# A change to a kernel

A Trainium2 kernel in raw Bass. Each change is traced through the code before it is run; then its result is given, and at the end why.

## The inputs

From the reference program:

~~~python
kernel_name = 'mk_cond_seq_d4_seqx_r4_3467d0'
~~~

The reference program's inputs, by name, type and shape:

~~~text
x: float32 [16, 256, 256]
cond_256: float32 [16, 64]
L0_cond_attn_gamma_w: float32 [256, 64]
L0_cond_attn_beta_w: float32 [256, 64]
L0_cond_W_q: float32 [256, 256]
L0_cond_W_k: float32 [256, 256]
L0_cond_W_v: float32 [256, 256]
L0_cond_W_o: float32 [256, 256]
L0_cond_attn_alpha_w: float32 [256, 64]
L0_cond_ffn_gamma_w: float32 [256, 64]
L0_cond_ffn_beta_w: float32 [256, 64]
L0_cond_gate_w: float32 [1024, 256]
L0_cond_hidden_w: float32 [1024, 256]
L0_cond_out_w: float32 [256, 1024]
L0_cond_out_b: float32 [256]
L0_cond_ffn_alpha_w: float32 [256, 64]
L1_cond_norm_w: float32 [256, 64]
L1_cond_up_w: float32 [2048, 256]
L1_cond_down_w: float32 [256, 1024]
L2_cond_Wd: float32 [128, 256]
L2_cond_bd: float32 [128]
L2_cond_Wu: float32 [256, 128]
L2_cond_bu: float32 [256]
L2_cond_Wdd: float32 [32768, 64]
L2_cond_bdd: float32 [32768]
L2_cond_Wdu: float32 [32768, 64]
L2_cond_bdu: float32 [32768]
L3_cond_weight: float32 [256]
L3_cond_bias: float32 [256]
L3_cond_lin_w: float32 [256, 64]
L3_cond_lin_b: float32 [256]
~~~

## The kernel

This version passes the check below. Parts that the changes do not touch are left out, as marked.

~~~python
from contextlib import ExitStack
import concourse.bass as bass
from concourse import mybir
F32 = mybir.dt.float32
F32R = mybir.dt.float32r
BF16 = mybir.dt.bfloat16
ALU = mybir.AluOpType
ACT = mybir.ActivationFunctionType
AX_X = mybir.AxisListType.X
P = 128
NB, T, D = 16, 256, 256
C = 64
DC = D // P
TT = T // P
H, DH = 16, 16
# ... lines 16 to 21 left out
SLOTS = 7
# ... lines 23 to 29 left out
class Batch:
    def __init__(self, i, off=0):
        self.i, self.off = i, off
    def of(self, mul, add=0):
        return self.i * mul + (self.off * mul + add)
    def follows(self):
        return not isinstance(self.i, int) or self.i + self.off > 0
class Count:
    def __init__(self, sem, per=1):
        self.sem, self.per = sem, per
    def at(self, batch, k=None, back=0):
        return batch.of(self.per, (self.per if k is None else k) - back * self.per)
# ... lines 42 to 45 left out
def build(nc, xT, condT, w_cond, w_qkvT, w_oT, w_ghT, w_outT, out_b, w_upT, w_downT,
          w_hyper, head_rows, adapt_w, adapt_b, bd, bu, ln_w, ln_b, lin_b, ident_in, out):
    with ExitStack() as ctx:
        def sb(name, shape, dt=F32, stack=ctx):
            return stack.enter_context(nc.sbuf_tensor(name, shape, dt))
        def sem(name, per=1):
            return Count(ctx.enter_context(nc.semaphore(name)), per)
        bank = [ctx.enter_context(nc.psum_tensor(f"bank{i}", [P, 512], F32)) for i in range(8)]
        def halves(i):
            return bank[i][:].rearrange("p (a n) -> p a n", a=2)
# ... lines 56 to 61 left out
        rows_of = sb("rows_of", [P, 2])
# ... lines 63 to 99 left out
        v_aug = sb("v_aug", [P, TT, H, 2 * DH])
        probs = sb("probs", [P, SLOTS, TT, T])
        qk_split = probs[:, 0:4].rearrange("p s k t -> p (s k t)").bitcast(F32R)\
            .rearrange("p (x t l n) -> p x t l n", x=2, t=2, l=2)
        neg_max = sb("neg_max", [P, TT, 2, NPAIR])
        den_raw = sb("den_raw", [P, T])
# ... lines 106 to 108 left out
        o_norm = sb("o_norm", [P, DC, T])
# ... lines 110 to 146 left out
               (w_ghT[P:D, :], gh_hi[:, 1, :], gh_lo[:, 1, :]),
               (w_outT.rearrange("(c p) n -> p c n", p=P), fo_hi[:].rearrange("p c n -> p (c n)"),
                fo_lo[:].rearrange("p c n -> p (c n)")),
               (w_upT[0:P, :], up_hi[:, 0, :], up_lo[:, 0, :]),
               (w_upT[P:D, :], up_hi[:, 1, :], up_lo[:, 1, :])]
        NRAW = len(raw)
        silu_g = sb("silu_g", [P, 2, T])
        act_f = sb("act_f", [P, 2, T])
        act_hi = sb("act_hi", [P, 3, T], F32R)
        act_lo = sb("act_lo", [P, 3, T], F32R)
        x2_new = sb("x2_new", [P, DC, T])
        sq3 = sb("sq3", [P, DC, T])
        h3_lo = sb("h3_lo", [P, DC, T], F32R)
        y3 = sb("y3", [P, TT])
        r3 = sb("r3", [P, TT])
        h3_hi = sb("h3_hi", [P, DC, T], F32R)
        x2 = sb("x2", [P, DC, T])
        gelu_g = sb("gelu_g", [P, 2, UW])
        act_u = sb("act_u", [P, TT, F])
        q_max = sb("q_max", [P, TT])
        q_part = sb("q_part", [P, TT, UC])
        q_clip = sb("q_clip", [P, TT])
        q_scale = sb("q_scale", [P, TT])
        q_back = sb("q_back", [P, TT])
        q_int = sb("q_int", [P, F], BF16)
        q_T = sb("q_T", [P, TT, FC, P], BF16)
        mlp_y = sb("mlp_y", [P, TT, D])
        x3 = sb("x3", [P, DC, T])
        adapt = sb("adapt", [P, 512])
        adapt_h = sb("adapt_h", [P, T])
        xc = sb("xc", [P, DC, T])
        sq4 = adapt[:].rearrange("p (c t) -> p c t", c=DC)
        y4 = sb("y4", [P, T])
        x_in_dma, x_res_dma = sem("x_in_dma", 32), sem("x_res_dma", 32)
        qk_dram_w, stack_dma = sem("qk_dram_w", 32), sem("stack_dma", 16 * 14)
        first_k_dma, x_ahead = sem("first_k_dma"), sem("x_ahead")
        max_dma = sem("max_dma", 32)
        par_f_dma, adapt_dma, out_dma = sem("par_f_dma", 16), sem("adapt_dma", 64), sem("out_dma", 16)
        n1_act, n1_pe, n1_dve = sem("n1_act", 3), sem("n1_pe"), sem("n1_dve", 6)
        n2_act, n2_pe, n2_dve, n2_hi = sem("n2_act", DC + 2), sem("n2_pe"), sem("n2_dve", 7), sem("n2_hi")
        n3_act, n3_pe, n3_dve, n3_hi, n3_lo = sem("n3_act", 3), sem("n3_pe"), sem("n3_dve", 4), sem("n3_hi", DC), sem("n3_lo", DC)
        n4_act, n4_pe, n4_dve = sem("n4_act", 2), sem("n4_pe", 2), sem("n4_dve", 5)
        q_mm, k_mm, v_mm = sem("q_mm"), sem("k_mm"), sem("v_mm", TT)
        qk_hi, qk_lo, v_ready = sem("qk_hi", 2), sem("qk_lo", 2), sem("v_ready", 2)
# ... lines 191 to 197 stand in the diff
        fo_mm, x2_dve = sem("fo_mm", FC), sem("x2_dve", DC)
        u_mm, u_gelu, u_dve = sem("u_mm", 8), sem("u_gelu", 8), sem("u_dve", 8)
        q_dve, qT_mm, qT_dve = sem("q_dve", 14), sem("qT_mm", 2), sem("qT_dve", 2)
        d_mm, y_dve, yT_mm, x3_dve, x2_cp = sem("d_mm", TT), sem("y_dve", 2), sem("yT_mm"), sem("x3_dve"), sem("x2_cp")
        adapt_w_ready, ad_mm, ad_h, au_mm, x4_dve = (sem("adapt_w_ready"), sem("ad_mm"), sem("ad_h"), sem("au_mm"),
                                                     sem("x4_dve", 2))
        y4_ln, x5_pool = sem("y4_ln"), sem("x5_pool", 4)
        t_qT, t_down, t_y, t_yT, t_x3, t_ad, t_adh, t_au, t_mean, t_xc, t_sq, t_var, t_ln, t_guess, t_mul = (
            sem(n) for n in ("t_qT", "t_down", "t_y", "t_yT", "t_x3", "t_ad", "t_adh", "t_au", "t_mean", "t_xc", "t_sq", "t_var",
                             "t_ln", "t_guess", "t_mul"))
        t_x4, t_newton, t_out = sem("t_x4", DC), sem("t_newton", 3), sem("t_out")
        t_part, t_out_dve = sem("t_part", TT * UC), sem("t_out_dve")
        TURN, DOWN = (0, 2), (1, 4)
        cond_in, cond_late, vec_in, small_in, qkv_in, wo_in = sem("cond_in"), sem("cond_late"), sem("vec_in"), sem("small_in"), sem("qkv_in"), sem("wo_in")
        raw_in = [sem(f"raw_in{i}") for i in range(NRAW)]
        down_in, cond_mm, cond_out, init_dma = sem("down_in"), sem("cond_mm"), sem("cond_out"), sem("init_dma")
        blank, consts, init_dve, init_pool = sem("blank"), sem("consts"), sem("init_dve"), sem("init_pool")
        par_ready = sem("par_ready")
        tanh_act, table, ternary, abs_mm = sem("tanh_act"), sem("table"), sem("ternary"), sem("abs_mm")
        w_hi, w_hi_dve, w_lo = sem("w_hi"), sem("w_hi_dve"), sem("w_lo")
        hyper_in = [sem(f"hyper_in{i}") for i in range(4)]
        hyper_late = [sem(f"hyper_late{i}") for i in range(2)]
        hyper_mm, hyper_ev, hyper_ev_dve = sem("hyper_mm"), sem("hyper_ev"), sem("hyper_ev_dve")
        hyper_out = [sem(f"hyper_out{i}") for i in range(4)]
        TABLE = 9 + 3 * DC
        EARLY = 6
        HYPER_DVE = (2, 12, 13)
        BESIDE = (1, 2, 4, 5, 7, 8)
        TERNARY = 4 + 3 * 4
        def rows(t):
            return t.rearrange("(c p) t -> p c t", p=P)
        def bat(b):
            return b.of(1)
        def batch_of(tensor, b):
            return tensor[bass.ds(bat(b), 1)].rearrange("o a b -> (o a) b")
        def cond_of(b, first, last):
            return cond_dram[:, bass.ds(bat(b), 1), first * DC:(last + 1) * DC].rearrange("p o k -> p (o k)")
        def hyper_load(eng, n):
            if n >= 4:
                eng.wait_ge(hyper_mm.sem, n - 3 if n < EARLY else n - 1)
            eng.dma_start(hyper[slot(n)][:], w_hyper[:, n * HYW:(n + 1) * HYW]).then_inc(landed(n)[0], 16)
        def hyper_store(eng, n):
            eng.dma_start(delta_dram[4 * n:4 * n + 4].rearrange("g r n -> (g r) n"), hyper_s[n % 4])\
                .then_inc(hyper_out[n % 4].sem, 16)
        def stack_k(eng, count):
            for a in range(2):
                even = slice(64 * a, 64 * a + 32, 2)
                odd = slice(64 * a + 1, 64 * a + 32, 2)
                third = slice(64 * a + 32, 64 * a + 64, 2)
                for rows_at, part in ((even, 0), (odd, 0), (third, 1)):
# ... lines 248 to 264 left out
        with nc.Block() as block:
            @block.sync
            def _(sp):
# ... lines 268 to 284 left out
                def stack_qk(b):
# ... lines 286 to 290 left out
                    for a in range(2):
                        even = slice(64 * a, 64 * a + 32, 2)
                        odd = slice(64 * a + 1, 64 * a + 32, 2)
                        third = slice(64 * a + 32, 64 * a + 64, 2)
                        for rows_at, part in ((even, 0), (odd, 1), (third, 0)):
# ... lines 296 to 413 left out
                for dst, src in ((ident, ident_in), (rows_of, head_rows), (bd_c, bd), (bu_c, bu), (adapt_base, adapt_w), (adapt_bias, adapt_b)):
# ... lines 415 to 428 left out
            def _(pool):
                def layer_out(b):
# ... lines 431 to 436 left out
                    for c in range(DC):
                        pool.tensor_scalar(xc[:, c, :], xc[:, c, :], neg_w2[:, c:c + 1], par_g[:, c:c + 1], ALU.mult, ALU.add)\
                            .then_inc(x5_pool.sem, 1)
                def sum_a(b):
                    pool.wait_ge(n1_act.sem, n1_act.at(b, 1))
                    pool.tensor_tensor(h1[:, 0, :], h1[:, 0, :], h1[:, 1, :], ALU.add).then_inc(n1_sum.sem, 1)
                def sum_g(b):
                    pool.wait_ge(n3_act.sem, n3_act.at(b, 1))
                    pool.tensor_tensor(sq3[:, 0, :], sq3[:, 0, :], sq3[:, 1, :], ALU.add).then_inc(n3_sum.sem, 1)
                def sum_x(b):
                    pool.wait_ge(x4_dve.sem, x4_dve.at(b))
                    pool.tensor_tensor(adapt_h[:], x3[:, 0, :], x3[:, 1, :], ALU.add).then_inc(n4_sum.sem, 1)
                def sum_square_x(b):
                    pool.wait_ge(n4_act.sem, n4_act.at(b, 1))
                    pool.tensor_tensor(sq4[:, 0, :], sq4[:, 0, :], sq4[:, 1, :], ALU.add).then_inc(n4_sum.sem, 1)
# ... lines 452 to 461 left out
                def run(a, f, g, nxt):
# ... lines 463 to 475 left out
                    if g:
# ... lines 477 to 481 left out
                        pool.tensor_tensor(adapt[:], adapt[:], adapt_base[:], ALU.add).then_inc(adapt_w_ready.sem, 1)
# ... lines 483 to 488 left out
                def adapter_weights(b):
                    pool.wait_ge(adapt_dma.sem, adapt_dma.at(b))
                    pool.tensor_tensor(adapt[:], adapt[:], adapt_base[:], ALU.add).then_inc(adapt_w_ready.sem, 1)
# ... lines 492 to 521 left out
            def _(pe):
# ... lines 523 to 535 left out
                def project_qk(b, only=(0, 1), second=False):
                    pe.wait_ge(n1_dve.sem, n1_dve.at(b))
                    if second:
# ... lines 539 to 541 left out
                    for x, done in ((0, q_mm), (1, k_mm)):
                        if x not in only:
                            continue
                        for t in range(2):
                            for c in range(DC):
                                mm = pe.matmul(halves(x)[:, t, :], w_qkv[:, c, x * D + t * P:x * D + (t + 1) * P], h1[:, c, :],
                                               start=(c == 0), stop=(c == DC - 1))
                        mm.then_inc(done.sem, 1)
                def project_v(b, t):
                    pe.wait_ge(n1_dve.sem, n1_dve.at(b))
                    if t == 0 and b.follows():
                        pe.wait_ge(o_dve.sem, o_dve.at(b, 5, back=1))
                    for c in range(DC):
                        mm = pe.matmul(halves(2)[:, t, :], h1[:, c, t * P:(t + 1) * P], w_qkv[:, c, 2 * D:3 * D],
                                       start=(c == 0), stop=(c == DC - 1))
                    mm.then_inc(v_mm.sem, 1)
                def max_scores(b, n):
                    pair, qt = n // 2, n % 2
                    if n == 0:
                        pe.wait_ge(stack_dma.sem, stack_dma.at(b, 16 * 8))
                        if starts(b):
                            pe.wait_ge(first_k_dma.sem, 16 * 6)
                    split = b if b.follows() else Batch(1)
                    if n == 0:
                        pe.wait_ge(qk_lo.sem, qk_lo.at(split, 1))
                    if n == 1:
                        pe.wait_ge(qk_lo.sem, qk_lo.at(split, 2))
                    if n == 2:
                        pe.wait_ge(v_ready.sem, v_ready.at(b))
                    if n >= 3:
                        pe.wait_ge(max_red.sem, max_red.at(b, n - 2))
                    pe.matmul(bank[n % 3][:], q_stack[:, pair, qt * P:(qt + 1) * P],
                              k_stack[:, 2 * pair:2 * pair + 2, :], start=True, stop=True).then_inc(max_mm.sem, 1)
                def max_turn(b):
                    pe.wait_ge(max_red.sem, max_red.at(b))
                    for t in range(TT):
                        mm = pe.transpose(bank[0][0:H, t * P:(t + 1) * P], neg_max[:, t].rearrange("p a m -> p (a m)"), ident[:])
                    mm.then_inc(max_t.sem, 1)
                def scores(b, h, nxt=None):
                    if h == 0:
                        pe.wait_ge(max_dma.sem, max_dma.at(b))
                        pe.wait_ge(max_row.sem, max_row.at(b))
                    if h >= 3 and h != 6:
                        pe.wait_ge(s_exp.sem, s_exp.at(b, h - (2 if h < 6 else 3)))
                    if h == 6 and nxt:
                        pe.wait_ge(n1_dve.sem, n1_dve.at(nxt, 4))
                    for k in range(TT):
                        mm = pe.matmul(halves(SCORE_BANKS[h])[:, k, :], k_stack[:, h, k * P:(k + 1) * P], q_stack[:, h // 2, :],
                                       start=True, stop=True)
                    mm.then_inc(s_mm.sem, 1)
                def attend(b, t):
                    pe.wait_ge(s_exp.sem, s_exp.at(b, 4 * t + 4))
                    pe.wait_ge(v_ready.sem, v_ready.at(b))
                    at = halves(2 + t // 2)
                    for k in range(TT):
                        for j in range(4):
                            mm = pe.matmul(at[32 * j:32 * j + 32, t % 2, :], v_aug[:, k, 4 * t + j, :], probs[:, (4 * t + j) % SLOTS, k, :],
                                           start=(k == 0), stop=(k == TT - 1), tile_position=(0, 32 * j))
                    mm.then_inc(pv_mm.sem, 1)
                def project(b):
                    pe.wait_ge(o_dve.sem, o_dve.at(b))
                    for m in range(DC):
                        for c in range(DC):
                            mm = pe.matmul(bank[WO_BANKS[m]][:, 0:T], w_o[:, c, m * P:(m + 1) * P], o_norm[:, c, :],
                                           start=(c == 0), stop=(c == DC - 1))
                        mm.then_inc(wo_mm.sem, 1)
                def norm_f(b):
                    if b.follows():
                        pe.wait_ge(g_dve.sem, g_dve.at(b, back=1))
                    for c in range(DC):
                        pe.wait_ge(n2_act.sem, n2_act.at(b, c + 1))
                        mm = pe.matmul(bank[4][:, 0:T], mean_w[:], h2[:, c, :], start=(c == 0), stop=(c == DC - 1))
                    mm.then_inc(n2_pe.sem, 1)
                def gate(b, c):
                    if c == 0:
                        pe.wait_ge(n2_dve.sem, n2_dve.at(b))
                        pe.wait_ge(n2_hi.sem, n2_hi.at(b))
                    if c >= 2:
                        pe.wait_ge(g_dve.sem, g_dve.at(b, c - 1))
                    at = halves(4 + c % 2)
                    for x in range(2):
                        n = 0
                        for w, h in ((gh_hi, h2_hi), (gh_lo, h2_hi), (gh_hi, h2_lo)):
                            for d in range(DC):
                                mm = pe.matmul(at[:, x, :], w[:, d, x * F + c * P:x * F + (c + 1) * P], h[:, d, :],
                                               start=(n == 0), stop=(n == 5))
                                n += 1
                    mm.then_inc(g_mm.sem, 1)
                def ffn_out(b, c):
                    pe.wait_ge(g_lo.sem, g_lo.at(b, c + 1))
                    if c == 0:
                        pe.wait_ge(x1_dve.sem, x1_dve.at(b))
                        if starts(b):
                            pe.wait_ge(w_lo.sem, 12)
                    for m in range(DC):
                        for n, (w, h) in enumerate(((fo_hi, act_hi), (fo_lo, act_hi), (fo_hi, act_lo))):
                            mm = pe.matmul(halves(3)[:, m, :], w[:, c, m * P:(m + 1) * P], h[:, c % 3, :],
                                           start=(c == 0 and m == 0 and n == 0), stop=(c == FC - 1 and n == 2),
                                           skip_group_check=True)
                    mm.then_inc(fo_mm.sem, 1)
                def drain_norm_g(b):
                    pe.wait_ge(n3_act.sem, n3_act.at(b, 1))
                    for t in range(TT):
                        for c in range(DC):
# ... lines 646 to 663 left out
                def up(b, n, last=False):
# ... lines 665 to 678 left out
                    for w, h in ((up_hi, h3_hi), (up_lo, h3_hi), (up_hi, h3_lo)):
                        for d in range(DC):
                            both = w[:, d, :].rearrange("p (x f) -> p x f", x=2)[:, :, c * UW:(c + 1) * UW]
                            mm = pe.matmul(halves(7 - n % 2), h[:, d, t * P:(t + 1) * P], both, start=(i == 0), stop=(i == 5))
# ... lines 683 to 692 left out
                def mlp_down(b, t):
                    pe.wait_ge(u_dve.sem, u_dve.at(b))
                    pe.wait_ge(qT_dve.sem, qT_dve.at(b, t + 1))
                    for c in range(FC):
                        mm = pe.matmul(halves(7)[:, t, :], q_T[:, t, c, :], down[:, c, :], start=(c == 0), stop=(c == FC - 1))
                    mm.then_inc(d_mm.sem, 1)
                def y_turn(b):
                    pe.wait_ge(y_dve.sem, y_dve.at(b))
                    for m in range(DC):
                        for t in range(TT):
                            mm = pe.transpose(halves(6)[:, m, t * P:(t + 1) * P], mlp_y[:, t, m * P:(m + 1) * P], ident[:])
# ... lines 704 to 710 left out
                def adapter_up(b):
                    pe.wait_ge(ad_h.sem, ad_h.at(b))
                    for m in range(DC):
                        mm = pe.matmul(halves(6)[:, m, :], adapt[:, 256 + m * P:256 + (m + 1) * P], adapt_h[:], start=True, stop=True)
# ... lines 715 to 938 left out
                project_qk(Batch(1), second=True)
                whole(pe, run, drain)
            @block.scalar
            def _(act):
                def square(dst, src, count):
                    act.activation(dst, src, ACT.Square).then_inc(count.sem, 1)
                def guess(y, bank_n, eps, count, b, k):
                    act.activation(y[:], bank[bank_n][:, 0:T], ACT.Ln, bias=eps).then_inc(count.sem, 1)
                    act.wait_ge(count.sem, count.at(b, k))
                    act.activation(y[:], y[:], ACT.Exp, scale=-0.5).then_inc(count.sem, 1)
                def square_a(b, x=x_in):
                    if x is x1:
                        act.wait_ge(x_ahead.sem, 16 * DC)
                    else:
                        act.wait_ge(x_in_dma.sem, x_in_dma.at(b, back=1))
                    act.wait_ge(v_mm.sem, v_mm.at(b, back=1))
                    square(h1[:], x[:], n1_act)
                def guess_a(b):
                    act.wait_ge(n1_pe.sem, n1_pe.at(b))
                    if b.follows():
                        act.wait_ge(n1_dve.sem, n1_dve.at(b, back=1))
                    guess(y1, 4, eps_rms, n1_act, b, 2)
                def split_qk(b, second=False):
                    if second:
                        act.wait_ge(qk_dram_w.sem, qk_dram_w.at(b, back=1))
                    elif b.follows():
                        act.wait_ge(pv_mm.sem, pv_mm.at(b, back=1))
                    for x, done in ((0, q_mm), (1, k_mm)):
                        act.wait_ge(done.sem, done.at(b))
                        act.activation(qk_split[:, x, :, 0, :], halves(x), ACT.Copy).then_inc(qk_hi.sem, 1)
                def copy_v(b):
                    act.wait_ge(v_mm.sem, v_mm.at(b))
                    to = v_aug[:].rearrange("p k h w -> p (k h) w").rearrange("p (c a j) w -> p c a j w", a=2, j=4)
                    at = bank[2][:].rearrange("p (c a j r) -> p c a j r", a=2, j=4, r=DH)
                    for a in range(2):
                        act.activation(to[:, :, a, :, DH * a:DH * (a + 1)], at[:, :, a], ACT.Copy).then_inc(v_ready.sem, 1)
                def max_row_out(b):
                    act.wait_ge(max_t.sem, max_t.at(b))
                    if b.follows():
                        act.wait_ge(max_dma.sem, max_dma.at(b, back=1))
                    act.activation(max_rows, bank[0][0:H, 0:T], ACT.Copy).then_inc(max_row.sem, 1)
                def exps(b, h):
                    act.wait_ge(s_mm.sem, s_mm.at(b, h + 1))
                    if h == 0:
                        act.wait_ge(qk_dram_w.sem, qk_dram_w.at(b if b.follows() else Batch(1)))
# ... lines 984 to 989 stand in the diff
                    act.wait_ge(den_act.sem, den_act.at(b, 2 * u + 1))
                    act.activation(den_y[:], den_y[:], ACT.Exp, scale=-1.0).then_inc(den_act.sem, 1)
                def square_f(b):
                    if b.follows():
                        act.wait_ge(n2_hi.sem, n2_hi.at(b, back=1))
                        act.wait_ge(n2_dve.sem, n2_dve.at(b, back=1))
                    for c in range(DC):
                        act.wait_ge(x1_dve.sem, x1_dve.at(b, c + 1))
                        square(h2[:, c, :], x1[:, c, :], n2_act)
                def guess_f(b):
                    act.wait_ge(n2_pe.sem, n2_pe.at(b))
                    guess(y2, 4, eps_rms, n2_act, b, DC + 1)
                def hi_f(b):
                    act.wait_ge(n2_dve.sem, n2_dve.at(b, 6))
                    if b.follows():
                        act.wait_ge(g_mm.sem, g_mm.at(b, back=1))
                    act.activation(h2_hi[:], h2[:], ACT.Copy).then_inc(n2_hi.sem, 1)
                def bias_x1(b):
                    act.wait_ge(n2_dve.sem, n2_dve.at(b, 4))
                    act.wait_ge(par_f_dma.sem, par_f_dma.at(b))
                    for c in range(DC):
                        act.activation(x1[:, c, :], x1[:, c, :], ACT.Identity, bias=par_f[:, 1, c:c + 1]).then_inc(x1_bias.sem, 1)
                def silu(b, c):
                    act.wait_ge(g_mm.sem, g_mm.at(b, c + 1))
                    if b.follows() or c > 1:
                        act.wait_ge(g_dve.sem, g_dve.at(b, c - 1))
                    act.activation(silu_g[:, c % 2, :], halves(4 + c % 2)[:, 0, :], ACT.Silu).then_inc(g_silu.sem, 1)
                def act_high(b, c):
                    act.wait_ge(g_dve.sem, g_dve.at(b, c + 1))
                    if b.follows() or c > 2:
                        act.wait_ge(fo_mm.sem, fo_mm.at(b, c - 2))
                    act.activation(act_hi[:, c % 3, :], act_f[:, c % 2, :], ACT.Copy).then_inc(g_hi.sem, 1)
                def square_g(b):
                    act.wait_ge(x2_dve.sem, x2_dve.at(b))
                    if b.follows():
                        act.wait_ge(n3_pe.sem, n3_pe.at(b, back=1))
                    square(sq3[:], x2_new[:], n3_act)
                def guess_g(b, at=7):
                    act.wait_ge(n3_pe.sem, n3_pe.at(b))
                    if b.follows():
                        act.wait_ge(n3_dve.sem, n3_dve.at(b, back=1))
                    act.activation(y3[:], bank[at][:, 0:TT], ACT.Ln, bias=eps_rms).then_inc(n3_act.sem, 1)
                    act.wait_ge(n3_act.sem, n3_act.at(b, 2))
                    act.activation(y3[:], y3[:], ACT.Exp, scale=-0.5).then_inc(n3_act.sem, 1)
                def keep_x2(b):
# ... lines 1035 to 1037 left out
                    act.activation(x2[:], x2_new[:], ACT.Copy).then_inc(x2_cp.sem, 1)
                def hi_g(b, c):
# ... lines 1040 to 1043 left out
                    act.activation(h3_hi[:, c, :], x2_new[:, c, :], ACT.Copy, scale=par_f[:, 2, c:c + 1]).then_inc(n3_hi.sem, 1)
                def gelu(b, n):
# ... lines 1046 to 1051 left out
                    act.activation(gelu_g[:, n % 2, :], halves(7 - n % 2)[:, 1, :], ACT.Gelu, scale=r3[:, t:t + 1])\
# ... lines 1053 to 1056 left out
                def guess_x(b):
# ... lines 1058 to 1062 left out
                    act.activation(y4[:], y4[:], ACT.Exp, scale=-0.5).then_inc(n4_act.sem, 1)
                def hyper_out_piece(n):
# ... lines 1065 to 1067 left out
                    act.activation(hyper_s[n % 4], bank[6 + n % 2][:], ACT.Copy, scale=0.1).then_inc(hyper_ev.sem, 1)
# ... lines 1069 to 1072 left out
                    if len(src.shape) == 3:
                        dst = dst.rearrange("p (c n) -> p c n", n=D)
                    act.dma_start(dst, src).then_inc(raw_in[n].sem, 16)
                def high_part(n):
                    act.wait_ge(raw_in[n].sem, 16)
                    if n >= 3:
                        act.wait_ge(cond_mm.sem, 2)
                        act.wait_ge(ternary.sem, TERNARY)
                    act.activation(raw[n][1], w_raw[:, n, :], ACT.Copy).then_inc(w_hi.sem, 1)
                def run(a, f, g, nxt):
                    if f:
                        act.preload_act_table_set("silu_and_others")
                    for c in range(FC + 1):
                        if a and c == FC:
                            max_row_out(a)
                        if f and c >= 1:
                            act_high(f, c - 1)
                        if f and c < FC:
                            silu(f, c)
                        if nxt and f and c == 1:
                            square_a(nxt)
                        if f and c == 2:
                            bias_x1(f)
                        if starts(f) and c in (2, 4):
                            high_part(2 + c // 2)
                        if starts(f) and c == 0:
                            raw_load(4)
                        if starts(f) and c in BESIDE[:5]:
                            hyper_out_piece(EARLY + BESIDE.index(c))
                    act.preload_act_table_set("natural_log_exp_and_others")
                    if nxt and f:
                        guess_a(nxt)
                    if starts(f):
                        hyper_out_piece(11)
                    if starts(a):
                        hyper_out_piece(0)
                        hyper_out_piece(1)
                        high_part(0)
                        act.wait_ge(max_dma.sem, max_dma.at(a))
                        raw_load(2)
                    for t in range(4):
                        for h in range(4 * t, 4 * t + 4):
                            if a:
# ... lines 1116 to 1121 stand in the diff
                            hi_g(f, c)
                    if a:
                        den_guess(a, 1)
                    if nxt and f:
                        split_qk(nxt)
                    if starts(f):
                        hyper_out_piece(14)
                        hyper_out_piece(15)
                    if starts(a):
                        hyper_out_piece(3)
                        hyper_out_piece(4)
                        high_part(2)
                    if g:
                        square_x(g)
                    if a:
                        square_f(a)
                    if f:
                        guess_g(f)
                    if g:
                        guess_x(g)
                    if a:
                        guess_f(a)
                    if starts(a):
                        act.wait_ge(stack_dma.sem, stack_dma.at(nxt, 16 * 8))
                        raw_load(3)
                    if starts(f):
                        for s in range(4):
                            act.wait_ge(hyper_out[s].sem, 16 * NHY // 4)
                    if f:
                        act.preload_act_table_set("gelu_and_others")
                    for n in range(8):
                        if f:
                            gelu(f, n)
                        if nxt and n == 1:
                            copy_v(nxt)
                        if f and n == 3:
                            keep_x2(f)
                        if a and n == 2:
                            hi_f(a)
                    if starts(a):
                        hyper_out_piece(5)
                def tail_square(t):
                    act.wait_ge(t_xc.sem, t + 1)
                    act.activation(h2[:, :, half(t)], xc[:, :, half(t)], ACT.Square).then_inc(t_sq.sem, 1)
                def tail_guess(t):
# ... lines 1167 to 1169 left out
                    act.activation(y4[:, half(t)], y4[:, half(t)], ACT.Exp, scale=-0.5).then_inc(t_guess.sem, 1)
                def tail_out(t):
                    act.wait_ge(t_mul.sem, t + 1)
                    act.activation(xc[:, 0, half(t)], xc[:, 0, half(t)], ACT.Identity, bias=par_g[:, 0:1],
                                   scale=neg_w2[:, 0:1]).then_inc(t_out.sem, 1)
# ... lines 1175 to 1217 left out
                                   bias=lin_b_c[:, c:c + 1]).then_inc(tanh_act.sem, 1)
                act.preload_act_table_set("natural_log_exp_and_others")
                split_qk(Batch(1), second=True)
                act.wait_ge(stack_dma.sem, stack_dma.at(Batch(0), 16 * 8))
                act.wait_ge(first_k_dma.sem, 16 * 6)
                raw_load(0)
                raw_load(1)
                whole(act, run, drain)
            @block.vector
            def _(dve):
                def newton(b, y, n, eps, count, k, to=None):
                    v = bank[n][:, 0:T]
                    dve.scalar_tensor_tensor(v, v, eps, y[:], ALU.add, ALU.mult).then_inc(count.sem, 1)
                    dve.wait_ge(count.sem, count.at(b, k + 1))
                    dve.tensor_tensor(v, v, y[:], ALU.mult).then_inc(count.sem, 1)
                    dve.wait_ge(count.sem, count.at(b, k + 2))
                    to = y[:] if to is None else to
                    dve.scalar_tensor_tensor(to, v, 3.0, y[:], ALU.subtract, ALU.mult).then_inc(count.sem, 1)
                    dve.wait_ge(count.sem, count.at(b, k + 3))
                def wide(y):
                    return y.rearrange("p (o t) -> p o t", o=1).broadcast_to([P, DC, T])
                def norm_a(b, x=x_in):
                    dve.wait_ge(n1_act.sem, n1_act.at(b))
                    newton(b, y1, 4, EPS_RMS, n1_dve, 0, to=bank[4][:, 0:T])
                    dve.tensor_tensor(h1[:], x[:], wide(bank[4][:, 0:T]), ALU.mult).then_inc(n1_dve.sem, 1)
                def scaled_a(b):
                    dve.wait_ge(n1_dve.sem, n1_dve.at(b, 4))
                    for c in range(DC):
                        dve.tensor_scalar(h1[:, c, :], h1[:, c, :], par_a1[:, 0, c:c + 1], par_a1[:, 1, c:c + 1],
                                          ALU.mult, ALU.add).then_inc(n1_dve.sem, 1)
                def low_qk(b, only=(0, 1)):
                    for x in only:
                        dve.wait_ge(qk_hi.sem, qk_hi.at(b, x + 1))
                        dve.tensor_tensor(qk_split[:, x, :, 1, :], halves(x), qk_split[:, x, :, 0, :].bitcast(F32), ALU.subtract)\
                            .then_inc(qk_lo.sem, 1)
                def row_max(b, n):
                    pair, qt = n // 2, n % 2
                    dve.wait_ge(max_mm.sem, max_mm.at(b, n + 1))
                    if n == 0:
                        if b.follows():
                            dve.wait_ge(max_t.sem, max_t.at(b, back=1))
                    dve.tensor_reduce(neg_max[:, qt, :, pair:pair + 1].rearrange("p a o -> p (a o)"), halves(n % 3), AX_X, ALU.max,
                                      negate=True).then_inc(max_red.sem, 1)
                def normalise(b, u, between=None):
                    k = 8 * u
                    even, odd = rows_of[:, 0:1], rows_of[:, 1:2]
                    tile, num = halves(2 + u), o_norm[:, u, :]
                    dve.wait_ge(pv_mm.sem, pv_mm.at(b, 2 * u + 2))
                    if u == 1:
                        dve.wait_ge(o_dve.sem, o_dve.at(b, 8))
# ... lines 1268 to 1282 stand in the diff
                    k, num = 8 * u, o_norm[:, u, :]
                    dve.wait_ge(den_act.sem, den_act.at(b, 2 * u + 2))
                    dve.wait_ge(o_dve.sem, o_dve.at(b, k + 5))
                    dve.tensor_tensor(den_x[:], den[:], den_y[:], ALU.mult).then_inc(o_dve.sem, 1)
                    dve.wait_ge(o_dve.sem, o_dve.at(b, k + 6))
                    dve.scalar_tensor_tensor(den_x[:], den_x[:], 2.0, den_y[:], ALU.subtract, ALU.mult).then_inc(o_dve.sem, 1)
                    dve.wait_ge(o_dve.sem, o_dve.at(b, k + 7))
                    dve.tensor_tensor(num, num, den_x[:], ALU.mult).then_inc(o_dve.sem, 1)
                def residual_1(b, chunks=range(DC)):
                    dve.wait_ge(x_res_dma.sem, x_res_dma.at(b))
                    if b.follows():
                        dve.wait_ge(x2_dve.sem, x2_dve.at(b, back=1))
                    for c in chunks:
                        dve.wait_ge(wo_mm.sem, wo_mm.at(b, c + 1))
                        dve.scalar_tensor_tensor(x1[:, c, :], bank[WO_BANKS[c]][:, 0:T], par_a2[:, 0, c:c + 1], x_res[:, c, :],
                                                 ALU.mult, ALU.add).then_inc(x1_dve.sem, 1)
                def norm_f(b):
                    dve.wait_ge(n2_act.sem, n2_act.at(b))
                    newton(b, y2, 4, EPS_RMS, n2_dve, 0, to=bank[4][:, 0:T])
                def scaled_f(b):
                    dve.tensor_tensor(h2[:], x1[:], wide(bank[4][:, 0:T]), ALU.mult).then_inc(n2_dve.sem, 1)
                    dve.wait_ge(n2_dve.sem, n2_dve.at(b, 4))
                    for c in range(DC):
                        dve.tensor_scalar(h2[:, c, :], h2[:, c, :], par_a2[:, 1, c:c + 1], par_a2[:, 2, c:c + 1],
                                          ALU.mult, ALU.add).then_inc(n2_dve.sem, 1)
                def low_f(b):
                    dve.wait_ge(n2_hi.sem, n2_hi.at(b))
                    if b.follows():
                        dve.wait_ge(g_mm.sem, g_mm.at(b, back=1))
                    dve.tensor_tensor(h2_lo[:], h2[:], h2_hi[:].bitcast(F32), ALU.subtract).then_inc(n2_dve.sem, 1)
                def gated(b, c):
                    dve.wait_ge(g_silu.sem, g_silu.at(b, c + 1))
                    if b.follows() or c > 1:
                        dve.wait_ge(g_lo.sem, g_lo.at(b, c - 1))
                    dve.tensor_tensor(act_f[:, c % 2, :], halves(4 + c % 2)[:, 1, :], silu_g[:, c % 2, :], ALU.mult)\
                        .then_inc(g_dve.sem, 1)
                def residual_2(b):
                    dve.wait_ge(fo_mm.sem, fo_mm.at(b))
                    dve.wait_ge(par_f_dma.sem, par_f_dma.at(b))
                    if b.follows():
                        dve.wait_ge(x2_cp.sem, x2_cp.at(b, back=1))
                        dve.wait_ge(n3_lo.sem, n3_lo.at(b, back=1))
                    dve.wait_ge(x1_bias.sem, x1_bias.at(b))
                    for c in range(DC):
                        dve.scalar_tensor_tensor(x2_new[:, c, :], halves(3)[:, c, :], par_f[:, 0, c:c + 1], x1[:, c, :],
                                                 ALU.mult, ALU.add).then_inc(x2_dve.sem, 1)
                def norm_g(b, at=7):
                    v = bank[at][:, 0:TT]
                    dve.wait_ge(n3_act.sem, n3_act.at(b))
                    dve.scalar_tensor_tensor(v, v, EPS_RMS, y3[:], ALU.add, ALU.mult).then_inc(n3_dve.sem, 1)
# ... lines 1333 to 1345 left out
                def gated_u(b, n):
# ... lines 1347 to 1350 left out
                    dve.tensor_tensor(act_u[:, t, c * UW:(c + 1) * UW], halves(7 - n % 2)[:, 0, :], gelu_g[:, n % 2, :],
# ... lines 1352 to 1368 left out
                def quantise_round(b, t):
                    m, k = slice(t, t + 1), 7 * t
                    dve.wait_ge(q_dve.sem, q_dve.at(b, k + 5))
                    dve.tensor_scalar(act_u[:, t], act_u[:, t], q_scale[:, m], MAGIC, ALU.mult, ALU.add).then_inc(q_dve.sem, 1)
# ... lines 1373 to 1386 left out
                def scaled_y(b):
# ... lines 1388 to 1390 left out
                    for t in range(TT):
                        dve.tensor_scalar(mlp_y[:, t, :], halves(7)[:, t, :], q_back[:, t:t + 1], None, ALU.mult)\
                            .then_inc(y_dve.sem, 1)
                def residual_3(b):
# ... lines 1395 to 1398 left out
                    dve.tensor_tensor(x3[:], halves(6), x2[:], ALU.add).then_inc(x3_dve.sem, 1)
                def relu(b):
# ... lines 1401 to 1403 left out
                    dve.tensor_scalar(adapt_h[:], bank[7][:, 0:T], bd_c[:], 0.0, ALU.add, ALU.max).then_inc(ad_h.sem, 1)
                def residual_4(b):
                    dve.wait_ge(au_mm.sem, au_mm.at(b))
                    for c in range(DC):
                        dve.scalar_tensor_tensor(x3[:, c, :], halves(6)[:, c, :], bu_c[:, c:c + 1], x3[:, c, :], ALU.add, ALU.add)\
# ... lines 1409 to 1424 left out
                def ternary_down():
# ... lines 1426 to 1434 left out
                    for n in range(4):
                        part = slice(512 * n, 512 * (n + 1))
                        dve.wait_ge(ternary.sem, 4 + 3 * n)
                        dve.tensor_scalar(w_part[:], w_down[:, part], w_rec, MAGIC, ALU.mult, ALU.add).then_inc(ternary.sem, 1)
# ... lines 1439 to 1521 left out
                def tail_out(t):
                    dve.wait_ge(t_mul.sem, t + 1)
                    dve.tensor_scalar(xc[:, 1, half(t)], xc[:, 1, half(t)], neg_w2[:, 1:2], par_g[:, 1:2], ALU.mult, ALU.add)\
# ... lines 1525 to 1532 left out
                def tail_x3(t):
                    dve.wait_ge(t_yT.sem, t + 1)
                    dve.tensor_tensor(x3[:, :, half(t)], bank[TURN[t]][:, 0:D].rearrange("p (c n) -> p c n", n=P),
                                      x2_new[:, :, half(t)], ALU.add).then_inc(t_x3.sem, 1)
                def tail_relu(t):
                    dve.wait_ge(t_ad.sem, t + 1)
                    dve.tensor_scalar(adapt_h[:, half(t)], bank[DOWN[t]][:, 0:P], bd_c[:], 0.0, ALU.add, ALU.max)\
                        .then_inc(t_adh.sem, 1)
                def tail_x4(t):
                    dve.wait_ge(t_au.sem, t + 1)
                    for c in range(DC):
                        dve.scalar_tensor_tensor(x3[:, c, half(t)], bank[TURN[t]][:, c * P:(c + 1) * P], bu_c[:, c:c + 1],
                                                 x3[:, c, half(t)], ALU.add, ALU.add).then_inc(t_x4.sem, 1)
# ... lines 1546 to 1552 left out
                def tail_norm(t):
                    v, y = bank[TURN[t]][:, 0:P], y4[:, half(t)]
                    dve.wait_ge(t_guess.sem, t + 1)
                    dve.scalar_tensor_tensor(v, v, EPS_LN, y, ALU.add, ALU.mult).then_inc(t_newton.sem, 1)
# ... lines 1557 to 1622 left out
                dve.memset(v_aug[:], 1.0).then_inc(init_dve.sem, 1)
                dve.wait_ge(consts.sem, 4)
                first = bank[3][:, 0:4 * NB].rearrange("p (m c b) -> p m c b", m=2, c=DC)
# ... lines 1626 to 1628 left out
                dve.tensor_scalar(par[:, A_GAMMA], first[:, 0], -0.5, None, ALU.mult).then_inc(table.sem, 1)
                dve.tensor_copy(par[:, A_BETA], first[:, 1]).then_inc(table.sem, 1)
# ... lines 1631 to 1638 left out
                dve.tensor_reduce(w_abs, w_down, AX_X, ALU.add, apply_absolute_value=True).then_inc(ternary.sem, 1)
# ... lines 1640 to 1648 left out
                dve.tensor_scalar(par[:, L1_SCALE], src[:, 6], 1.0, None, ALU.add).then_inc(table.sem, 1)
                dve.tensor_copy(par[:, F_ALPHA], src[:, 5]).then_inc(table.sem, 1)
                for c in range(DC):
                    dve.tensor_scalar(tanh_t[:, c, :], tanh_t[:, c, :], ln_b_c[:, c:c + 1], ln_w_c[:, c:c + 1],
                                      ALU.add, ALU.mult).then_inc(table.sem, 1)
                dve.wait_ge(table.sem, 7 + DC)
                for c in range(DC):
                    dve.tensor_scalar(par[:, ALPHA_B, c, :], par[:, F_ALPHA, c, :], out_b_c[:, c:c + 1], None,
                                      ALU.mult).then_inc(table.sem, 1)
                    dve.tensor_scalar(par[:, OFFSET, c, :], tanh_t[:, c, :], ln_b_c[:, c:c + 1], None, ALU.add)\
# ... lines 1659 to 1663 left out
                dve.scalar_tensor_tensor(adapt_base[:], adapt_bias[:], 0.1, adapt_base[:], ALU.mult, ALU.add)\
# ... lines 1665 to 1711 left out
~~~

## The check

Each version is built for the chip and then run in the instruction-level simulator with its race detector on. The run must end, and the outputs must be finite and agree with the reference within bounds. A version can fail by a data race, a semaphore race, a deadlock, NaN or inf, wrong values, a read of memory that it has not written, or a refusal by the build. The simulator fills memory that was never written with NaN and refuses most reads of bytes that still belong to an earlier tile.

## Change 1, to the kernel above

~~~diff
--- before.py
+++ after.py
@@ -191,7 +191,7 @@
         max_mm, max_red = sem("max_mm", 16), sem("max_red", 16)
         max_t, max_row = sem("max_t"), sem("max_row")
         s_mm, s_exp, pv_mm = sem("s_mm", 16), sem("s_exp", 16), sem("pv_mm", 4)
-        den_act, o_dve = sem("den_act", 4), sem("o_dve", 16)
+        den_act, o_dve, o_act = sem("den_act", 4), sem("o_dve", 16), sem("o_act", 2)
         n1_sum, n3_sum, n4_sum = sem("n1_sum"), sem("n3_sum"), sem("n4_sum", 2)
         wo_mm, x1_dve, x1_bias = sem("wo_mm", DC), sem("x1_dve", 2), sem("x1_bias", DC)
         g_mm, g_silu, g_dve, g_hi, g_lo = (sem(n, FC) for n in ("g_mm", "g_silu", "g_dve", "g_hi", "g_lo"))
@@ -984,6 +984,14 @@
                     if h >= SLOTS:
                         act.wait_ge(pv_mm.sem, pv_mm.at(b, (h - SLOTS) // 4 + 1))
                     act.activation(probs[:, h % SLOTS], halves(SCORE_BANKS[h]), ACT.Exp, scale=float(H / D) ** 0.5).then_inc(s_exp.sem, 1)
+                def masked(b):
+                    tile = halves(3)[:, 0, :]
+                    act.wait_ge(pv_mm.sem, pv_mm.at(b, 3))
+                    act.wait_ge(o_dve.sem, o_dve.at(b, 3))
+                    act.activation(den_raw[:], tile, ACT.Copy, scale=rows_of[:, 1:2]).then_inc(o_act.sem, 1)
+                    if b.follows():
+                        act.wait_ge(wo_mm.sem, wo_mm.at(b, back=1))
+                    act.activation(o_norm[:, 1, :], tile, ACT.Copy, scale=rows_of[:, 0:1]).then_inc(o_act.sem, 1)
                 def den_guess(b, u):
                     act.wait_ge(o_dve.sem, o_dve.at(b, 8 * u + 3))
                     act.activation(den_y[:], den[:], ACT.Ln).then_inc(den_act.sem, 1)
@@ -1116,6 +1124,8 @@
                                 if h == H - 1:
                                     den_guess(a, 0)
                                 exps(a, h)
+                    if a:
+                        masked(a)
                     if f:
                         square_g(f)
                         for c in range(DC):
@@ -1268,15 +1278,23 @@
                     if u == 0 and b.follows():
                         dve.wait_ge(wo_mm.sem, wo_mm.at(b, back=1))
                         dve.wait_ge(o_dve.sem, o_dve.at(b, back=1))
-                    dve.tensor_scalar(den_raw[:], tile[:, 0, :], odd, None, ALU.mult).then_inc(o_dve.sem, 1)
-                    dve.wait_ge(o_dve.sem, o_dve.at(b, k + 1))
-                    dve.scalar_tensor_tensor(den_raw[:], tile[:, 1, :], even, den_raw[:], ALU.mult, ALU.add).then_inc(o_dve.sem, 1)
+                    if u == 0:
+                        dve.tensor_scalar(den_raw[:], tile[:, 0, :], odd, None, ALU.mult).then_inc(o_dve.sem, 1)
+                        dve.wait_ge(o_dve.sem, o_dve.at(b, k + 1))
+                    else:
+                        dve.wait_ge(o_act.sem, o_act.at(b, 1))
+                    dve.scalar_tensor_tensor(den_raw[:], tile[:, 1, :], even, den_raw[:], ALU.mult, ALU.add)\
+                        .then_inc(o_dve.sem, 1 if u == 0 else 2)
                     dve.wait_ge(o_dve.sem, o_dve.at(b, k + 2))
                     dve.tensor_copy(idle, eps_rms)
                     dve.stream_shuffle(den[:], den_raw[:], [(DH + i) % 32 for i in range(32)]).then_inc(o_dve.sem, 1)
-                    dve.tensor_scalar(num, tile[:, 0, :], even, None, ALU.mult).then_inc(o_dve.sem, 1)
-                    dve.wait_ge(o_dve.sem, o_dve.at(b, k + 4))
-                    dve.scalar_tensor_tensor(num, tile[:, 1, :], odd, num, ALU.mult, ALU.add).then_inc(o_dve.sem, 1)
+                    if u == 0:
+                        dve.tensor_scalar(num, tile[:, 0, :], even, None, ALU.mult).then_inc(o_dve.sem, 1)
+                        dve.wait_ge(o_dve.sem, o_dve.at(b, k + 4))
+                    else:
+                        dve.wait_ge(o_act.sem, o_act.at(b, 2))
+                    dve.scalar_tensor_tensor(num, tile[:, 1, :], odd, num, ALU.mult, ALU.add)\
+                        .then_inc(o_dve.sem, 1 if u == 0 else 2)
                     if between:
                         relu(between)
                 def normalised(b, u):
~~~

### Trace

1. The hunks in order.
 - Semaphores: adds `o_act`, per 2.
 - New ACT function `masked(b)`: reads `halves(3)[:, 0, :]` (PSUM bank 3) twice with `rows_of` scales, writes `den_raw` and `o_norm[:, 1, :]`, and increments `o_act` twice. It waits on `pv_mm` 3, `o_dve` 3 and, for a following batch, `wo_mm` back 1.
 - ACT `run`: calls `masked(a)` after the score loop, before `square_g(f)`.
 - DVE `normalise`: for u == 1 the two `tensor_scalar` operations on `tile[:, 0, :]` become waits on `o_act` 1 and 2, and the two following fused operations increment `o_dve` by 2.

2. Semaphore totals. For u = 0, `o_dve` gets 1+1+1+1+1 in `normalise` and 3 in `normalised`, which is 8. For u = 1 it gets 2 (value 10), 1 (11), 2 (13), then 14, 15, 16. The waits at k+2 = 10, k+5 = 13, k+6 = 14 and k+7 = 15 all match. The removed k+1 and k+4 waits leave with the operations they followed. Nothing printed waits for 9 or 12, and `den_guess(b, 1)` waits for 11. `o_act` gets 2 per batch, matching `sem("o_act", 2)`, from one engine in one order. The counts hold.

3. Are the operands legal and written? ACT may read PSUM and SBUF and may write SBUF. A Copy with a [P, 1] scale already stands in `hi_g`. `rows_of` is loaded by an initial DMA, and the DVE reads it in `normalise(b, 0)`. ACT's wait for `o_dve` 3 comes after the first two of those DVE reads, so that load is ordered before ACT too. The bank half is written by `attend(b, 2)`: `halves(2 + 2 // 2)` is bank 3, index `t % 2` = 0, with four 32-row outputs filling 128 partitions. `pv_mm` 3 covers it.

4. Could `den_raw` be overwritten too early? Its last u = 0 reader is the shuffle, whose increment makes `o_dve` 3, and ACT waits `o_dve.at(b, 3)`. In batch 0 the value is 3, in batch 5 it is 83. The DVE fused operation then waits `o_act` 1 (batch 5: 11) before reading `den_raw`. Both directions are ordered.

5. Could `o_norm[:, 1, :]` be overwritten too early? Its old reader is `project(b-1)`, and `wo_mm.at(b, back=1)` covers both of its chunks. The old DVE writes of batch b-1 precede `o_dve.at(b, 3)`. The DVE waits `o_act` 2 before it accumulates into `num`. `project(b)` waits for the full `o_dve`. That tile is safe.

6. Can the new waits form a cycle? `masked` needs `attend(b, 2)`, which needs `s_exp` 12. ACT has issued all sixteen exponentials by then. It also needs `o_dve` 3, which `den_guess(a, 0)` already required before `exps(a, 15)`. Neither depends on `o_act`. The DVE needs ACT only to reach `masked`, with no printed ACT wait between `exps(a, 15)` and it. The order of PE and DVE calls in their `run` functions is left out, but no cycle appears in print.

7. Later writers of bank 3. `ffn_out(b, 0)` waits `x1_dve.at(b)`, which needs `wo_mm`, hence full `o_dve`, hence `o_act` 2. The bank's later reuse is ordered after both ACT reads.

8. What else touches bank 3 while ACT reads? `attend(b, 3)` is `at = halves(2 + 3 // 2)`, again bank 3, index 1. It waits `s_exp.at(b, 4 * 3 + 4)`, which is 16, and `v_ready`. `masked` waits `pv_mm.at(b, 3)`, not 4. For batch 0: `exps(a, 15)` raises `s_exp` to 16. PE is then free to start eight matmuls into `bank3[:, 256:512]`. ACT, next on its own queue, needs `pv_mm` ≥ 3 and `o_dve` ≥ 3. The second was met before `exps(a, 15)`, and the first needs only `attend(0, 2)`, released by `s_exp` 12. PE therefore writes bank 3 on all four quadrants while ACT reads bank 3 on all 128 partitions.

9. Does any line order the two? `attend(b, 3)` waits on nothing that `masked` increments: `o_act` is awaited only in the DVE's `normalise`. `masked` waits on no increment of `attend(b, 3)`, which is `pv_mm` 4. The `wo_mm` wait concerns the previous batch. The bytes are disjoint, columns 0:256 against 256:512, so values alone would not show it. But the Trainium skill's PSUM page says a TensorE write and a ScalarE read in one bank and quadrant collide even at disjoint columns, and that guarding must go by bank. The old code read bank 3 only after `pv_mm.at(b, 2 * u + 2)`, which is 4 for u = 1, so it had no such overlap.

10. A second pair. After `o_act` 1 and `pv_mm` 4 the DVE runs `scalar_tensor_tensor(den_raw[:], tile[:, 1, :], ...)` on bank 3. ACT's second activation of `masked` reads bank 3 in the same stretch, since only `o_act` 1 has been awaited. The same page counts reads by two engines on one bank and quadrant as a collision. The DVE's `o_act` 2 wait comes only before its second fused operation, too late for this one.

11. Elsewhere the printed code keeps engines apart by bank. `gated` waits for `silu` on the shared bank, `low_qk` waits for `qk_hi`, and `project` uses a separate bank for each `m`.

12. Weighing. Counts, SBUF hazards, operands and progress close. The unordered sharing of bank 3 by ACT and `attend(b, 3)` is met first, in the first attention batch, and the ACT and DVE reads follow. Values would probably be right if the collision went unnoticed, so the remaining doubt is how the detector treats disjoint columns. The forecast is a data race by PSUM bank conflict.

Verdict before the run: it fails with a data race (chance of passing: 22 in 100).

### Result

The version failed with a data race.

~~~text
PsumBankConflict: PSUM bank conflict (core 0): PE WRITE(bank3) and the earlier Activation READ(bank3) both use PSUM bank 3, partitions 0-31, and nothing orders them: the earlier instruction is Activation instruction #43 and engine PE is only synchronized with Activation instructions through #41.
Prior Instruction I-3262 : ACT Activation out=[dt.float32@o_norm_set+256:[[512, 128], [1, 256]]] in=[dt.float32@bank3_set:[[512, 128], [1, 256]], 0, dt.float32@rows_of_set:[[2, 128], [1, 1]], 0] func=ActivationFunctionType.Copy  update:S[o_act]++1
Current Instruction I-910 :  PE Matmult wait:S[v_ready]>=2 out=[dt.float32@bank3_set+256:[[512, 32], [1, 256]]] in=[dt.float32@probs_set+2560:[[3584, 128], [1, 256]], dt.float32@v_aug_set+384:[[1024, 128], [1, 32]]] start_tensor_calc=True stop_tensor_calc=False tile_size=(128, 32) tile_position=(0, 0) 
~~~

## Trying a fix

Steps 8 and 9 found it: I-3262 is the first `masked(0)` activation (Activation #43), I-910 the first matmul of `attend(0, 3)`, synchronized only through #41. PE must await `o_act` 2 there; `pv_mm` 4 then also orders the DVE read of step 10.

~~~diff
--- before.py
+++ after.py
@@ -593,4 +593,6 @@
                     pe.wait_ge(s_exp.sem, s_exp.at(b, 4 * t + 4))
                     pe.wait_ge(v_ready.sem, v_ready.at(b))
+                    if t == 3:
+                        pe.wait_ge(o_act.sem, o_act.at(b))
                     at = halves(2 + t // 2)
                     for k in range(TT):
~~~

Both ACT reads of bank 3 now precede `attend(b, 3)`, and the DVE reads it only after `pv_mm` 4, so all three engines are in order. No count changes. The new wait adds a cycle risk, but `masked` needs only `pv_mm` 3, `o_dve` 3 and the previous batch's `wo_mm`, all likely earlier in the queues. The left-out run orders and a hidden second fault remain the doubt. Chance of passing: 86 in 100.

The patched version passed the check.

The race detector reported no unordered access in that run; the patched version was not run on a chip. The cause says "the first `masked(0)` activation", but the message's output is `o_norm_set+256`, which is the second one. The patch cures the fault: both ACT reads of bank 3 now precede `attend(b, 3)`. It gives up the overlap of that call with `masked`; the DVE's `o_act` waits are now redundant.

## Why change 1 failed

The rule that decides goes by PSUM bank and quadrant, not by columns; the Trainium skill's PSUM page gives it and the check enforces it. Before the change `normalise` was the reader of the attention outputs in bank 3, and its wait for `pv_mm` 4 at u = 1 let every `attend` write finish first.

A chip would be harmed when the accesses overlap: that page reports `PSUM_COLLISION`, status 1004, and wrong data for colliding reads, disjoint columns included (not run here).

The trace in hindsight. The forecast was right. Step 8 decided it by setting `pv_mm.at(b, 3)` against `attend(b, 3)` in the same bank, and step 9 closed the search for an ordering line. The result settles step 12's doubt: the detector does count disjoint columns of one bank. Steps 9 and 12 expect the values to stay right; that can hold only in the simulator, since colliding reads on a chip mostly return wrong data. Step 10's second pair, ACT and DVE both reading bank 3, was not reported: the message names only the first pair, so the run does not show whether the detector counts two reads. The patched version orders it too, through `pv_mm` 4, which now follows `o_act` 2. Step 6 rested in part on left-out `run` functions of PE and DVE, and said so. Step 11's separate banks for `project` rest on `WO_BANKS`, whose values are not printed.

To carry over. When a PSUM access moves to another engine or behind an earlier semaphore count, list every access by the other engines to the same bank and quadrants, other columns included, and find the wait that orders each against the moved access.
